# A change to a kernel

A Trainium2 kernel in raw Bass. Each change is traced through the code before it is run; then its result is given, and at the end why.

## The inputs

From the reference program:

~~~python
kernel_name = 'mk_early_fusion_embed_d1_tok_img1024_r4_794f15'
~~~

The reference program's inputs, by name, type and shape:

~~~text
x: float32 [16, 3, 96, 96]
x_txt: int32 [16, 32]
L0_tok_W: float32 [256, 768]
L0_tok_b: float32 [256]
L0_txt_weight_l: float32 [32000, 128]
L0_txt_weight_r: float32 [128, 256]
L0_attn_W_q: float32 [256, 1024]
L0_attn_W_k: float32 [256, 1024]
L0_attn_W_v: float32 [256, 1024]
L0_attn_W_gate: float32 [256, 1024]
L0_attn_b_gate: float32 [1024]
L0_attn_W_o: float32 [1024, 256]
L0_ffn_Wg: float32 [256, 8]
L0_ffn_W1: float32 [8, 256, 512]
L0_ffn_b1: float32 [8, 512]
L0_ffn_W2: float32 [8, 512, 256]
L0_ffn_b2: float32 [8, 256]
~~~

## The kernel

This version passes the check below. Parts that the changes do not touch are left out, as marked.

~~~python
from contextlib import ExitStack
import numpy as np
import concourse.bass as bass
from concourse import mybir
F32 = mybir.dt.float32
F32R = mybir.dt.float32r
I32 = mybir.dt.int32
U32 = mybir.dt.uint32
ALU = mybir.AluOpType
ACT = mybir.ActivationFunctionType
AX_X = mybir.AxisListType.X
P = 128
B, NP, NT = 16, 36, 32
T = NP + NT
TOK = B * T
D, PD = 256, 768
# ... lines 17 to 19 left out
HP = H // 2
E, FH = 8, 512
DC, PC, FC = D // P, PD // P, FH // P
HALF = TOK // 2
GB = 4
G = B // GB
# ... lines 26 to 40 left out
    end, at, parts = GT * (g + 1), 0, []
# ... lines 42 to 51 left out
RT = -(-TOK // P)
DUP = RT * P - TOK
PICKS = 2
# ... lines 55 to 67 stand in the diff
        cursor = [16512]
        def sb(name, shape, dt=F32, at=None):
            c = cursor if at is None else at
            t = nc.alloc_sbuf_tensor_at(name, shape, dt, offset=c[0])
            c[0] += -(-int(np.prod(shape[1:])) * 4 // 32) * 32
            assert c[0] <= nc.sbuf_usable_end
            return t
        hT = sb("hT", [P, DC, TOK])
        at_xn = cursor[0]
        xnhi = sb("xnhi", [P, DC, TOK], F32R)
# ... lines 78 to 84 stand in the diff
        ident = sb("ident", [P, P])
        mean_w = sb("mean_w", [P, P])
# ... lines 87 to 90 left out
        u_ok = sb("u_ok", [P, B])
        ok_col = sb("ok_col", [P, 1])
# ... lines 93 to 98 stand in the diff
        steps = sb("steps", [P, E, BN])
        block_start = sb("block_start", [P, NB])
        block_no = sb("block_no", [P, NB, E])
        place = sb("place", [P, P])
        row_no = sb("row_no", [P, RT, PICKS])
        ones_e = sb("ones_e", [P, E])
        spare_no = sb("spare_no", [P, NB])
        top = sb("top", [P, RT, E])
        topi = sb("topi", [P, RT, E], U32)
        low = sb("low", [P, RT, E])
# ... lines 109 to 112 left out
        before = sb("before", [P, E])
# ... lines 114 to 148 left out
        over = [start_w]
# ... lines 150 to 152 left out
        assert PICKS * RT * D <= E * WF
        w2 = sb("w2", [P, E, WF], at=over)
        b2 = sb("b2", [P, E, D], at=over)
        hrow = sb("hrow", [P, RT, D], at=over)
        at_place = sb("at_place", [P, A, P], F32R, at=over)
# ... lines 158 to 165 stand in the diff
        rstd_r = sb("rstd_r", [P, RT], at=over)
# ... lines 167 to 181 stand in the diff
        token = sb("token", [P, NB], at=over)
        spare = sb("spare", [P, NB], at=over)
# ... lines 184 to 196 left out
        over = [start]
# ... lines 198 to 206 left out
        ps = ctx.enter_context(nc.psum_tensor("ps", [P, 8, 512], F32))
# ... lines 208 to 214 left out
        def squares(c):
            return oT[:, DC * c:DC * (c + 1), 0:HALF]
        def rstd(c):
# ... lines 218 to 223 stand in the diff
            return (token0(r) + P - 1) // GT
        s_idx_in, s_idx, s_gath = sem("s_idx_in"), sem("s_idx"), sem("s_gath")
        s_emb_in = [sem(f"s_emb_in{i}") for i in range(EP + 1)]
        s_wr, s_wo, s_wg = sem("s_wr"), sem("s_wo"), sem("s_wg")
        s_const = sem("s_const")
        s_gt_mm, s_gt = sem("s_gt_mm"), sem("s_gt")
        s_patch_mm, s_text_mm, s_emb, s_txt = sem("s_patch_mm"), sem("s_text_mm"), sem("s_emb"), sem("s_txt")
        s_mean, s_xc, s_sq, s_var, s_std = sem("s_mean"), sem("s_xc"), sem("s_sq"), sem("s_var"), sem("s_std")
        s_rstd, s_xn, s_xnhi, s_xnlo = sem("s_rstd"), sem("s_xn"), sem("s_xnhi"), sem("s_xnlo")
        s_wload = [sem("s_wload0"), sem("s_wload1")]
        s_whi, s_wlo = sem("s_whi"), sem("s_wlo")
        s_proj, s_exp, s_u, s_scan, s_ku = sem("s_proj"), sem("s_exp"), sem("s_u"), sem("s_scan"), sem("s_ku")
        s_uok, s_qraw, s_a, s_qa = sem("s_uok"), sem("s_qraw"), sem("s_a"), sem("s_qa")
        s_vmm, s_vev, s_pmm, s_p, s_omm, s_o = (sem(n) for n in ("s_vmm", "s_vev", "s_pmm", "s_p", "s_omm", "s_o"))
        s_wv, s_wvhi, s_wvlo = sem("s_wv"), sem("s_wvhi"), sem("s_wvlo")
# ... lines 239 to 246 stand in the diff
        s_prob, s_exps, s_share, s_place, s_entry, s_tabmm, s_owner, s_tab = (
            sem(n) for n in ("s_prob", "s_exps", "s_share", "s_place", "s_entry", "s_tabmm", "s_owner", "s_tab"))
        s_w1, s_w2, s_bias, s_w1hi, s_w1lo, s_xthi = (
            sem(n) for n in ("s_w1", "s_w2", "s_bias", "s_w1hi", "s_w1lo", "s_xthi"))
        s_gx = [sem(f"s_gx{i}") for i in range(XG)]
        s_tx, s_xt, s_up, s_hb, s_th, s_hr, s_dn, s_yb = (
            sem(n) for n in ("s_tx", "s_xt", "s_up", "s_hb", "s_th", "s_hr", "s_dn", "s_yb"))
        s_gw, s_gset, s_gproj, s_gread, s_gterm, s_gbc, s_gdone = (
            sem(n) for n in ("s_gw", "s_gset", "s_gproj", "s_gread", "s_gterm", "s_gbc", "s_gdone"))
        s_link, s_link2, s_first, s_causal = sem("s_link"), sem("s_link2"), sem("s_first"), sem("s_causal")
        block = ctx.enter_context(nc.Block())
        def early(n, count):
            return isinstance(n, int) and n < count
        def proj_done(hp, mat, c):
# ... lines 261 to 267 stand in the diff
                return FIRST
            return {} if hp // 2 + 1 >= IT else ODD if hp % 2 else EVEN
        @block.sync
        def _(sp):
            sp.dma_start(idx_i[:], x_idx).then_inc(s_idx_in, 16)
            for i in range(EP):
                k = slice(i * PC // EP, (i + 1) * PC // EP)
                sp.dma_start(wtok[:, k], w_tok[:, k]).then_inc(s_emb_in[i], 16)
                sp.dma_start(pt[:, 0, k], patches[0, :, k]).then_inc(s_emb_in[i], 16)
# ... lines 277 to 289 stand in the diff
                sp.dma_start(wv[:], w_v[k]).then_inc(s_wv, 16)
            load_value_weights(1)
            for hp in range(1, HP):
                if hp + 1 < HP:
                    sp.wait_ge(s_wlo, hp)
                    sp.dma_start(wraw[(hp + 1) % 2][:], w_attn[hp + 1, :, 0:WA + 1]).then_inc(s_wload[(hp + 1) % 2], 16)
# ... lines 296 to 298 left out
                for e in (hp - 1,) if hp < HP - 1 else (hp - 1, hp):
                    sp.dma_start(w1[:, e], w_1[:, e]).then_inc(s_w1, 16)
            sp.wait_ge(s_ok, 1)
            in_range = sp.value_load(ok_sum[0:1, 0:1], min_val=0, max_val=P)
            with sp.If(in_range < P):
                with sp.Fori(0, HP) as hp:
                    sp.wait_ge(s_gdone, hp + 1)
                    sp.dma_start(gw[:], w_attn[bass.ds(hp, 1)].rearrange("o p n -> (o p) n")
                                 ).then_inc(s_gw, 16)
            sp.wait_ge(s_way, 1)
            sp.wait_ge(s_o, 4 * HP)
            sp.dma_start(w2[:], w_2).then_inc(s_w2, 16)
            sp.dma_start(b2[:], b_2.to_broadcast([P, E * D])).then_inc(s_bias, 16)
            for r in range(RT):
                sp.wait_ge(s_norm, r + 1)
                p0 = DUP if r == RT - 1 else 0
                for i in range(PICKS):
                    at = i * TOK + token0(r)
                    sp.dma_start(xrows[at + p0:at + P], xrow[p0:P, r]).then_inc(s_xrows, 16)
            sp.wait_ge(s_xrows, 16 * PICKS * RT)
            for i in range(NY):
                sp.wait_ge(s_scat[i], 16 * len(range(i, NB, NY)))
# ... lines 321 to 326 left out
            for n, (r0, r1) in enumerate(COMB):
                sp.wait_ge(s_comb, n + 1)
# ... lines 329 to 342 left out
        def _(pe):
# ... lines 344 to 353 left out
            def embed_text(c):
                if c == 0:
                    pe.wait_ge(s_const, 5)
                    pe.wait_ge(s_gath, 16 * G)
# ... lines 358 to 366 left out
            def mean(c):
                pe.wait_ge(s_emb, c + 1)
                pe.wait_ge(s_txt, c + 1)
# ... lines 370 to 374 left out
            def variance(c):
                pe.wait_ge(s_sq, c + 1)
                for j in range(2):
                    for m in range(DC):
# ... lines 379 to 384 stand in the diff
            def project(hp, par, mat, c):
                k = proj_slot(hp, mat, c)
# ... lines 387 to 389 left out
                three(pe, [ps[:, 2 * k + j, 0:GT] for j in range(2)], pairs).then_inc(s_proj, 1)
            def first_projections():
# ... lines 392 to 397 stand in the diff
                pe.wait_ge(s_wvlo, 1)
                first_values(0)
# ... lines 400 to 409 left out
            def value_tiles(j, bank):
                for q in range(2 if j < VC - 1 else 1):
                    r = 2 * j + q
                    w = P if r < VT - 1 else VTAIL
                    tok = slice(r * P, r * P + w)
# ... lines 415 to 435 left out
            def mix(a, par, g, bank=7):
                pe.wait_ge(s_p, 4 * a + g + 1)
                pe.wait_ge(s_vev, VC * (a // 2) + g + 2)
                if early(a, HP) and a == HP - 1 and g:
                    pe.wait_ge(s_o, 4 * a + g - 1)
                elif not (early(a, 1) and g == 0):
                    pe.wait_ge(s_o, 4 * a + g)
                new = GT * g
                for r, t0, t1, at in PARTS[g]:
                    for lo, hi in ((t0, min(new, t1)), (max(new, t0), t1)):
                        for h in range(2 if lo < hi else 0):
                            last = pe.matmul(ps[DK * h:DK * (h + 1), bank, lo - GT * g:hi - GT * g],
                                             vt[(a // 2) % 2][:, r, par * P + DK * h:par * P + DK * (h + 1)],
                                             pb[g % 2][:, h, at + lo - t0:at + hi - t0],
                                             start=r == 2 * g, stop=r == 2 * g + 2)
                    new = max(new, t1)
                last.then_inc(s_omm, 1)
            def pair_step(hp):
# ... lines 454 to 458 left out
                if early(hp, 2):
                    pe.wait_ge(s_exp, 2)
# ... lines 461 to 472 stand in the diff
                chunk(1)
                pe.wait_ge(s_exp, 2 * hp + 2)
                project(hp, par, KEY, 1)
                mix(hp - 1, 1 - par, 0)
# ... lines 477 to 490 left out
            embed_patches(1)
            embed_text(0)
# ... lines 493 to 502 stand in the diff
            mix(HP - 2, 0, G - 1)
            pe.wait_ge(s_okcol, 1)
            pe.wait_ge(s_vev, VC * IT)
# ... lines 506 to 521 stand in the diff
            pair_scores(HP - 1, 1, 0)
            out_part(1, 0, HP - 1)
            mix(HP - 1, 1, 0, bank=6)
            pair_scores(HP - 1, 1, 1)
            out_part(2, 0, 4)
# ... lines 527 to 534 left out
            def general():
                with pe.Fori(0, HP) as hp:
# ... lines 537 to 548 left out
                    with pe.Fori(0, T) as d:
                        pe.wait_ge(s_gterm, T * hp + d + 1)
# ... lines 551 to 555 left out
            pe.wait_ge(s_ok, 1)
            in_range = pe.value_load(ok_sum[0:1, 0:1], min_val=0, max_val=P)
# ... lines 558 to 654 stand in the diff
                    buf, count = b % XG, 16 * (b // XG + 1)
                pe.wait_ge(s_gx[buf], count)
                if not early(b, 2):
# ... lines 658 to 684 left out
            def down(b, par):
# ... lines 686 to 689 left out
                for j in range(FC):
                    last = pe.matmul(ps[:, 5 + par, 0:D], hr[par][:, j * P:(j + 1) * P],
                                     w2[:, bass.ds(e, 1), j * D:(j + 1) * D].rearrange("p o n -> p (o n)"),
                                     start=(j == 0), stop=(j == FC - 1))
                last.then_inc(s_dn, 1)
            def block_step(b, par, buf=None, count=None):
                up(b + 1, 1 - par)
# ... lines 697 to 710 stand in the diff
            pe.wait_ge(s_hrow, RT)
            turn_x(0, 0)
# ... lines 713 to 730 left out
        def _(act):
# ... lines 732 to 742 left out
            def deviation(c):
                act.wait_ge(s_var, c + 1)
                act.activation(banks(deviation_at(c)), slot(2 * c), ACT.Sqrt, bias=eps[:]).then_inc(s_std, 1)
            def split_stream(c):
                act.wait_ge(s_xn, c + 1)
                act.activation(xnhi[:, :, c * HALF:(c + 1) * HALF], xc[:, c], ACT.Copy).then_inc(s_xnhi, 1)
            def load_table(func):
                act.activation(warm[:], eps[:], func)
            def split_pair(hp, par, wload):
# ... lines 752 to 755 left out
                act.activation(bneg[par][:], wraw[par][:, WA:WA + 1], ACT.Copy, scale=-1.0).then_inc(s_whi, 1)
            def split_values(k):
# ... lines 758 to 760 left out
                act.activation(wvhi[:], wv[:], ACT.Copy).then_inc(s_wvhi, 1)
            def evacuate_gate(hp, par, c):
                tok = slice(c * HALF, (c + 1) * HALF)
                act.wait_ge(s_whi, hp + 1)
                act.wait_ge(s_proj, proj_done(hp, GATE, c))
                if not early(hp, 1):
                    act.wait_ge(s_scan, 2 * hp - 1 + c)
                later = u_g[:, tok].rearrange("p (b t) -> p b t", t=T)[:, :, 1:T]
                act.activation(u_g[:, tok].rearrange("p (j b t) -> p j b t", j=2, t=T)[:, :, :, 1:T],
                               slot(proj_slot(hp, GATE, c)).rearrange("p j (b t) -> p j b t", t=T)[:, :, :, 1:T],
                               ACT.Exp, bias=bneg[par][:], scale=-1.0).then_inc(s_exp, 1)
                act.wait_ge(s_exp, 2 * hp + 1 + c)
                act.activation(later, later, ACT.Copy, bias=1.0).then_inc(s_u, 1)
            def evacuate_q(hp, c):
# ... lines 775 to 777 left out
                act.activation(half(qraw, c), slot(proj_slot(hp, QUERY, c)), ACT.Copy).then_inc(s_qraw, 1)
            def evacuate_values(k, j, bank=6):
# ... lines 780 to 783 left out
                else:
                    act.activation(vt[k % 2][0:VTAIL, 2 * j], ps[0:VTAIL, bank, 0:VW], ACT.Copy).then_inc(s_vev, 1)
            def evacuate_o(a, g, bank=7):
                act.wait_ge(s_omm, 4 * a + g + 1)
                act.activation(oT[:, a, g * GT:(g + 1) * GT], ps[:, bank, 0:GT], ACT.Copy
                               ).then_inc(s_o, 1)
            def pair_step(hp):
                par, chunks = hp % 2, value_chunks(hp)
                def chunk(at):
# ... lines 793 to 801 stand in the diff
                evacuate_o(hp - 1, 0)
                chunk(2)
# ... lines 804 to 810 left out
            def split_expert(e):
                act.activation(w1hi[:, e], w1[:, e], ACT.Copy).then_inc(s_w1hi, 1)
            act.wait_ge(s_const, 4)
# ... lines 814 to 851 left out
            def general():
                with act.Fori(0, HP) as hp:
                    act.wait_ge(s_gw, 16 * hp + 16)
                    act.wait_ge(s_gdone, hp + 1)
                    act.activation(gneg[:], gw[:, WA:WA + 1], ACT.Copy, scale=-1.0).then_inc(s_gset, 1)
# ... lines 857 to 865 left out
            def relu(b, par):
# ... lines 867 to 871 left out
                for j in range(FC):
                    col = b1[:, bass.ds(e, 1), j:j + 1].rearrange("p o n -> p (o n)")
                    last = act.activation(hr[par][:, j * P:(j + 1) * P], ps[:, 3 + par, j * P:(j + 1) * P], ACT.Relu,
                                          bias=col)
                last.then_inc(s_hr, 1)
            load_table(ACT.Sqrt)
            def deviation_of(r):
                act.wait_ge(s_mom, r + 1)
# ... lines 880 to 924 stand in the diff
            act.wait_ge(s_owner, 1)
            act.wait_ge(s_bias, 32)
# ... lines 927 to 934 left out
        def _(dve):
            links = [0]
            def link(ins):
                links[0] += 1
                ins.then_inc(s_link, 1)
                dve.wait_ge(s_link, links[0])
# ... lines 941 to 948 left out
            def embed_text(c):
# ... lines 950 to 954 left out
                last.then_inc(s_txt, 1)
            def centre(c):
                dve.wait_ge(s_mean, c + 1)
                dve.wait_ge(s_emb, c + 1)
                dve.wait_ge(s_txt, c + 1)
# ... lines 960 to 965 stand in the diff
                dve.wait_ge(s_rstd, c + 1)
                dve.wait_ge(s_sq, c + 1)
                for m in range(DC):
                    last = dve.tensor_tensor(xc[:, c, m, :], xc[:, c, m, :], rstd(c), ALU.mult)
                last.then_inc(s_xn, 1)
            def split_stream(c):
                dve.wait_ge(s_xnhi, c + 1)
                tok = slice(c * HALF, (c + 1) * HALF)
                dve.tensor_tensor(xnlo[:, :, tok], xc[:, c], xnhi[:, :, tok].bitcast(F32), ALU.subtract
                                  ).then_inc(s_xnlo, 1)
            def scan(hp, c):
# ... lines 977 to 979 left out
                dve.tensor_tensor_scan(U[:, c * HALF:(c + 1) * HALF], u_g[:, c * HALF:(c + 1) * HALF], first[:],
                                       1.0, ALU.mult, ALU.add).then_inc(s_scan, 1)
            def decay_keys(hp, par, c):
# ... lines 983 to 986 left out
                dve.tensor_tensor(half(kU[par][:, 0:TOK], c), slot(proj_slot(hp, KEY, c)), half(U, c), ALU.mult).then_inc(s_ku, 1)
            def in_bounds(hp):
                dve.wait_ge(s_uok, hp + 1)
                dve.scalar_tensor_tensor(u_ok[:], U[:].rearrange("p (b t) -> p b t", t=T)[:, :, T - 1], U_LIMIT,
                                         u_ok[:], ALU.is_le, ALU.mult).then_inc(s_uok, 1)
# ... lines 992 to 995 left out
            def mask(a, g, bank=4):
# ... lines 997 to 1000 left out
                dve.tensor_tensor(pb[g % 2][:, :, 0:PW[g]].bitcast(U32), ps[:, bank:bank + 2, 0:PW[g]].bitcast(U32), keep,
                                  ALU.bitwise_and).then_inc(s_p, 1)
# ... lines 1003 to 1016 left out
            embed_text(0)
# ... lines 1018 to 1024 stand in the diff
            for i in range(2):
                dve.memset(kU[i][:, TOK:VT * P], 0.0)
                dve.memset(vt[i][VTAIL:P, VT - 1], 0.0)
            dve.wait_ge(s_const, 6)
            dve.tensor_scalar(causal[:].bitcast(I32), causal[:], -1.0, None, ALU.mult)
# ... lines 1030 to 1045 left out
            def general():
# ... lines 1047 to 1056 left out
                with dve.Fori(0, HP) as hp:
# ... lines 1058 to 1067 left out
                    with dve.Fori(0, T, 2) as d:
                        for i in range(2):
                            dve.tensor_tensor(gprod[:], gq[:], gk[i][:], ALU.mult).then_inc(s_gterm, 1)
# ... lines 1071 to 1075 left out
                            dve.wait_ge(s_gbc, T * hp + d + i + 1)
# ... lines 1077 to 1084 left out
            with dve.If(in_range < P):
                general()
# ... lines 1087 to 1093 stand in the diff
                link(dve.reciprocal(rstd_r[:, r:r + 1], std[:, r:r + 1]))
                dve.wait_ge(s_mom, r + 1)
# ... lines 1096 to 1108 stand in the diff
                dve.wait_ge(s_count, r + n)
                dve.wait_ge(s_pick, r + n)
                dve.tensor_tensor(rank_e[:, 0:PICKS * n], rank[:, a],
                                  pick[:, r:r + n].bitcast(F32).rearrange("p r i e -> p (r i) e"), ALU.mult
# ... lines 1113 to 1158 stand in the diff
            link(dve.tensor_reduce(blocks[:, 1:1 + E], more[:], AX_X, ALU.add))
            link(dve.tensor_tensor_scan(before[:], ones_e[:], blocks[:, 0:E], 0.0, ALU.mult, ALU.add))
            find_places(RT - 1, 1)
# ... lines 1162 to 1168 stand in the diff
                dve.tensor_tensor(in_block[:, a], block_start[:].unsqueeze(1).to_broadcast([P, RT, NB]),
                                  border[:, a].unsqueeze(2).to_broadcast([P, RT, NB]), ALU.is_equal).then_inc(s_entry, 1)
            link(dve.tensor_tensor(passed[:], before[:].unsqueeze(1).to_broadcast([P, NB, E]), block_no[:], ALU.is_le))
            link(dve.tensor_reduce(owner[:], passed[:], AX_X, ALU.add))
            dve.tensor_scalar(owner_i[:], owner[:], -1.0, None, ALU.add).then_inc(s_owner, 1)
            dve.wait_ge(s_tabmm, 1)
            dve.tensor_scalar(gather_u[:], ps[:, 6, 0:NB], -1.0, 0.0, ALU.add, ALU.max).then_inc(s_tab, 1)
            link(dve.tensor_copy(table[:], ps[:, 6, 0:NB]))
# ... lines 1177 to 1183 stand in the diff
                link(dve.reciprocal(rs[:, 0, :], rs[:, 0, :]))
                link(dve.tensor_tensor(pr[:], pr[:], rs[:, 0, :].unsqueeze(2).to_broadcast([P, RT, E]), ALU.mult))
                link(dve.tensor_tensor(rs[:, 1, :], pr[:, :, 0], pr[:, :, 1], ALU.add))
                link(dve.reciprocal(rs[:, 1, :], rs[:, 1, :]))
# ... lines 1188 to 1190 left out
            def copy_x(b, par):
# ... lines 1192 to 1194 left out
                dve.tensor_copy(xthi[par][:], ps[:, 7 * par, 0:D]).then_inc(s_xthi, 1)
# ... lines 1196 to 1245 left out
        def _(pool):
# ... lines 1247 to 1302 left out
            def scale_q(hp, par):
                for c in range(2):
# ... lines 1305 to 1308 left out
                    tok = slice(c * HALF, (c + 1) * HALF)
# ... lines 1310 to 1328 left out
            for e in range(E):
                pool.wait_ge(s_w1hi, e + 1)
                pool.tensor_tensor(w1lo[:, e], w1[:, e], w1hi[:, e].bitcast(F32), ALU.subtract).then_inc(s_w1lo, 1)
            def gather(b):
                if b >= XG:
                    pool.wait_ge(s_tx, b - XG + 1)
                pool.indirect_dma_start(out=xg[b % XG][:], out_offset=None, in_=xrows,
                                        in_offset=bass.IndirectOffsetOnAxis(ap=gather_u[:, b:b + 1], axis=0),
                                        bounds_check=PICKS * TOK - 1).then_inc(s_gx[b % XG], 16)
# ... lines 1338 to 1344 left out
            pool.wait_ge(s_xrows, 16 * PICKS * RT)
# ... lines 1346 to 1352 left out
def kernel(x, x_txt, L0_tok_W, L0_tok_b, L0_txt_weight_l, L0_txt_weight_r, L0_attn_W_q, L0_attn_W_k, L0_attn_W_v,
# ... lines 1354 to 1359 left out
    def rows(w, n):
        w = a(w)
        return w.reshape(n, P, w.shape[-1]).transpose(1, 0, 2)
# ... lines 1363 to 1365 left out
    arrays = {
        "x_idx": c(a(x_txt).reshape(G, P).T),
        "patches": c(runs.transpose(0, 3, 2, 1)),
        "w_tok": c(rows(a(L0_tok_W).T, PC)),
        "b_tok": c(a(L0_tok_b).reshape(DC, P).T),
        "w_l": c(a(L0_txt_weight_l)),
        "w_r": c(a(L0_txt_weight_r)),
# ... lines 1373 to 1378 stand in the diff
        "b_1": c(a(L0_ffn_b1).reshape(E, FC, P).transpose(2, 0, 1)),
        "b_2": a(L0_ffn_b2).reshape(1, E * D),
    }
    nc = bacc.Bacc("TRN2", target_bir_lowering=False, num_devices=1)
    ins = {n: nc.dram_tensor(n, v.shape, mybir.dt.from_np(v.dtype), kind="ExternalInput").ap()
           for n, v in arrays.items()}
    out = nc.dram_tensor("out", (TOK, D), F32, kind="ExternalOutput").ap()
    xrows = nc.dram_tensor("xrows", (PICKS * TOK, D), F32, kind="Internal").ap()
    yrows = nc.dram_tensor("yrows", (PICKS * TOK + NB * P, D), F32, kind="Internal").ap()
# ... lines 1388 to 1390 left out
~~~

## The check

Each version is built for the chip and then run in the instruction-level simulator with its race detector on. The run must end, and the outputs must be finite and agree with the reference within bounds. A version can fail by a data race, a semaphore race, a deadlock, NaN or inf, wrong values, a read of memory that it has not written, or a refusal by the build. The simulator fills memory that was never written with NaN and refuses most reads of bytes that still belong to an earlier tile. The race detector takes semaphore waits and drains, with what follows from them, as order. Queue order serves between TensorE's matmuls and transposes, except in the row-tile case below; on another engine it does not order a compute instruction's write after an earlier compute instruction's read, whatever the distance. It also counts as data races, when nothing orders them, two engines on one PSUM bank and 32-partition quadrant, reads included; two matmuls from different row tiles of one tiling mode into one bank and quadrant; and two Pool instructions in which different Q7 cores both read or both write the same 16 partitions, the cores being counted from each operand's start partition. A wait on an engine's compute instruction covers its earlier compute instructions. Most reads of SBUF or PSUM bytes last written under another tensor's name are refused, padding included.

## Change 1, to the kernel above

~~~diff
--- before.py
+++ after.py
@@ -55,13 +55,15 @@
 A = PICKS * RT
 NB = (PICKS * TOK - E) // P + E
 BN = -(-TOK // P)
-OPB = (0, 1, 2, 3, 5)
+OPB = (0, 1, 2, 3, 5, 4)
+OW = D + E
+LG = slice(P, P + E)
 XG = 3
 NY = 4
 COMB = ((0, 3), (3, 6), (6, 8), (8, 9))
 UNROLL = 2 * XG
 assert (NB - 6) % UNROLL == 0
-def build(nc, x_idx, patches, w_tok, b_tok, w_l, w_r, w_attn, w_v, w_o, w_gate, w_1, w_2, b_1, b_2, out, xrows, yrows):
+def build(nc, x_idx, patches, w_tok, b_tok, w_l, w_r, w_attn, w_v, w_o, w_ot, w_gate, w_1, w_2, b_1, b_2, out, xrows, yrows):
     with ExitStack() as ctx:
         def sem(name):
             return ctx.enter_context(nc.semaphore(name))
@@ -78,7 +80,7 @@
         xnlo = sb("xnlo", [P, DC, TOK], F32R)
         start_o = cursor[0]
         oT = sb("oT", [P, HP, TOK])
-        wo = sb("wo", [P, HP, D])
+        wo = sb("wo", [P, HP, OW])
         end_o = cursor[0]
         causal = sb("causal", [P, sum(PW)])
         first = sb("first", [P, HALF])
@@ -93,6 +95,7 @@
         ok_sum = sb("ok_sum", [1, 1], I32)
         b1 = sb("b1", [P, E, FC])
         wg = sb("wg", [P, DC, E])
+        own = sb("own", [P, DC, P + E])
         tri = sb("tri", [P, P], F32R)
         ones_m = sb("ones_m", [P, P], F32R)
         expert_no = sb("expert_no", [P, RT, PICKS, E])
@@ -158,8 +161,9 @@
         assert over[0] <= start_hi
         over = [at_xn]
         xrow = sb("xrow", [P, RT, D], at=over)
-        xT = [sb(f"xT{i}", [P, D], at=over) for i in range(2)]
         pick = sb("pick", [P, RT, PICKS, E], F32R, at=over)
+        prev = sb("prev", [P, RT, E], F32R, at=over)
+        pair_e = sb("pair_e", [P, E], at=over)
         spread = [sb(f"spread{i}", [P, 6], at=over) for i in range(2)]
         moments = sb("moments", [P, RT, 2], at=over)
         std = sb("std", [P, RT], at=over)
@@ -167,15 +171,13 @@
         shift = sb("shift", [P, RT], at=over)
         rank_e = sb("rank_e", [P, 2 * PICKS, E], at=over)
         rank_f = sb("rank_f", [P, A], at=over)
-        rank_i = sb("rank_i", [P, A], I32, at=over)
-        place_i = sb("place_i", [P, A], I32, at=over)
         place_of = sb("place_of", [P, A], at=over)
+        high = sb("high", [P, A], at=over)
         assert over[0] <= start_o
         over = [start_o]
         more = sb("more", [P, E, BN], at=over)
         base_e = sb("base_e", [P, A, E], at=over)
         base = sb("base", [P, A], at=over)
-        high = sb("high", [P, A], at=over)
         border = sb("border", [P, A], at=over)
         in_block = sb("in_block", [P, A, NB], F32R, at=over)
         table = sb("table", [P, NB], at=over)
@@ -218,6 +220,11 @@
             return oT[:, 2 * DC + c, 0:HALF]
         def deviation_at(c):
             return oT[:, 2 * DC + 2 + c, 0:HALF]
+        wot = oT[:, 0:4, HALF:HALF + 512]
+        def summed(r):
+            return ps[:, OPB[r % len(OPB)], 0:2 * (P + E)].rearrange("p (c n) -> p c n", n=P + E)[:, :, 0:P]
+        def gated(r):
+            return ps[:, OPB[r % len(OPB)], LG]
         def token0(r):
             return min(r * P, TOK - P)
         def last_group(r):
@@ -239,8 +246,8 @@
         s_okcol, s_okmm, s_ok, s_way = sem("s_okcol"), sem("s_okmm"), sem("s_ok"), sem("s_way")
         s_op, s_mom, s_std2, s_shift, s_norm, s_hrow = (
             sem(n) for n in ("s_op", "s_mom", "s_std2", "s_shift", "s_norm", "s_hrow"))
-        s_turn, s_xT, s_lgmm, s_pick, s_count, s_ranked = (
-            sem(n) for n in ("s_turn", "s_xT", "s_lgmm", "s_pick", "s_count", "s_ranked"))
+        s_pick, s_prev, s_count, s_ranked = (sem(n) for n in ("s_pick", "s_prev", "s_count", "s_ranked"))
+        s_wot, s_gmean, s_own, s_wogmm, s_wog = (sem(n) for n in ("s_wot", "s_gmean", "s_own", "s_wogmm", "s_wog"))
         s_xrows, s_out = sem("s_xrows"), sem("s_out")
         s_yin, s_comb = [sem(f"s_yin{i}") for i in range(len(COMB))], sem("s_comb")
         s_scat = [sem(f"s_scat{i}") for i in range(NY)]
@@ -261,7 +268,7 @@
             return MATS * c + mat + 1 if early(hp, 1) else 2 * MATS * hp + 2 * mat + c + 1
         def proj_slot(hp, mat, c):
             return {GATE: 0, KEY: 1, QUERY: 3}[mat] if early(hp, 1) else c
-        EVEN, ODD = {2: 0, 4: 1, 5: 2}, {3: 3, 5: 4}
+        EVEN, ODD = {3: 0, 4: 1, 5: 2}, {3: 3, 5: 4}
         FIRST = {1: 0, 2: 1, 3: 2, 4: 3, 5: 4}
         def value_chunks(hp):
             if hp == 1:
@@ -277,13 +284,16 @@
                 if i == 0:
                     sp.dma_start(wr[:], w_r).then_inc(s_wr, 16)
                     sp.dma_start(btok[:], b_tok).then_inc(s_wr, 16)
+                    sp.dma_start(wg[:], w_gate).then_inc(s_wg, 16)
             sp.dma_start(pt[:, 1], patches[1]).then_inc(s_emb_in[EP], 16)
             for hp in range(2):
                 sp.dma_start(wraw[hp][:], w_attn[hp, :, 0:WA + 1]).then_inc(s_wload[hp], 16)
                 if hp == 0:
                     sp.dma_start(wv[:], w_v[0]).then_inc(s_wv, 16)
-            sp.dma_start(wo[:], w_o).then_inc(s_wo, 16)
-            sp.dma_start(wg[:], w_gate).then_inc(s_wg, 16)
+            sp.dma_start(wot, w_ot).then_inc(s_wot, 16)
+            for m in range(DC):
+                o = m * (P + E)
+                sp.dma_start(wo[:, :, o:o + P], w_o[:, :, m * P:(m + 1) * P]).then_inc(s_wo, 16)
             sp.dma_start(b1[:], b_1).then_inc(s_bias, 16)
             def load_value_weights(k):
                 sp.wait_ge(s_wvlo, k)
@@ -379,6 +389,20 @@
                         last = pe.matmul(ps[:, 4 * c + j, 0:GT], mean_w[:], banks(squares(c)[:, m, :])[:, j, :],
                                          start=(m == 0), stop=(m == DC - 1))
                 last.then_inc(s_var, 1)
+            def gate_means():
+                pe.wait_ge(s_wg, 16)
+                pe.wait_ge(s_txt, 1)
+                for m in range(DC):
+                    last = pe.matmul(ps[:, 2, 0:E], mean_w[:], wg[:, m, :], start=(m == 0), stop=(m == DC - 1))
+                last.then_inc(s_gmean, 1)
+            def gate_of_heads():
+                pe.wait_ge(s_own, 1)
+                pe.wait_ge(s_wot, 16)
+                for a in range(HP):
+                    for m in range(DC):
+                        last = pe.matmul(ps[:, 2, (1 + a) * E:(2 + a) * E], wot[:, 2 * m + a // 4, a % 4 * P:(a % 4 + 1) * P],
+                                         own[:, m, P * (1 - m):P * (1 - m) + E], start=(m == 0), stop=(m == DC - 1))
+                last.then_inc(s_wogmm, 1)
             def keep_warm(n, bank):
                 for _ in range(n):
                     pe.matmul(ps[:, bank, :], mean_w[:], first[:, 0:512], start=True, stop=True)
@@ -392,6 +416,7 @@
                 pe.wait_ge(s_wlo, 1)
                 pe.wait_ge(s_xnlo, 1)
                 project(0, 0, GATE, 0)
+                pe.wait_ge(s_wog, 1)
                 project(0, 0, KEY, 0)
                 project(0, 0, QUERY, 0)
                 pe.wait_ge(s_std, 2)
@@ -461,12 +486,12 @@
                     pe.wait_ge(s_ku, 2)
                 pe.wait_ge(s_qraw, 2 * hp - 1)
                 project(hp, par, GATE, 0)
-                if not early(hp, 2):
-                    mix(hp - 2, par, G - 1)
                 pe.wait_ge(s_qraw, 2 * hp)
                 project(hp, par, GATE, 1)
                 if early(hp, 2):
                     pe.wait_ge(s_vev, VC)
+                else:
+                    mix(hp - 2, par, G - 1)
                 pair_scores(hp - 1, 1 - par, 0)
                 pe.wait_ge(s_exp, 2 * hp + 1)
                 project(hp, par, KEY, 0)
@@ -493,10 +518,12 @@
             embed_text(1)
             mean(0)
             mean(1)
+            gate_means()
             pe.wait_ge(s_const, 6)
             variance(0)
             variance(1)
-            keep_warm(7, 7)
+            keep_warm(3, 7)
+            gate_of_heads()
             first_projections()
             for hp in range(1, HP):
                 pair_step(hp)
@@ -506,16 +533,15 @@
             pe.matmul(ps[0:1, 6, 0:1], ok_col[:, 0:1], ones[:, 0:1], start=True, stop=True).then_inc(s_okmm, 1)
             def out_part(r, a0, a1):
                 tok, bank = slice(token0(r), token0(r) + P), OPB[r % len(OPB)]
-                if a0 == 0:
-                    if r >= len(OPB):
-                        pe.wait_ge(s_hrow, r - len(OPB) + 1)
-                    for m in range(DC):
-                        pe.matmul(ps[:, bank, m * P:(m + 1) * P], hT[:, m, tok], ident[:], start=(m == 0), stop=False)
+                if a0 == 0 and r >= len(OPB):
+                    pe.wait_ge(s_hrow, r - len(OPB) + 1)
                 for a in range(a0, a1):
-                    last = pe.matmul(ps[:, bank, 0:D], oT[:, a, tok], wo[:, a, :], start=False, stop=(a == HP - 1))
+                    last = pe.matmul(ps[:, bank, 0:OW], oT[:, a, tok], wo[:, a, :], start=(a == 0), stop=(a == HP - 1))
+                    for m in range(DC if a == 0 else 0):
+                        pe.matmul(ps[:, bank, m * P:m * P + P + E], hT[:, m, tok], own[:, m, :], start=False, stop=False)
                 if a1 == HP:
                     last.then_inc(s_op, 1)
-            pe.wait_ge(s_wo, 16)
+            pe.wait_ge(s_wo, 16 * DC)
             pe.wait_ge(s_qraw, 2 * HP)
             pe.wait_ge(s_o, 4 * (HP - 2) + 2)
             out_part(0, 0, HP - 1)
@@ -558,97 +584,52 @@
             with pe.If(in_range < P):
                 for r in range(4):
                     tok = slice(token0(r), token0(r) + P)
-                    pe.matmul(ps[:, OPB[r], 0:D], oT[:, 0, tok], wo[:, 0, :], start=False, stop=True)
+                    pe.matmul(ps[:, OPB[r], 0:OW], oT[:, 0, tok], wo[:, 0, :], start=False, stop=True)
                 general()
                 pe.wait_ge(s_way, 1)
                 for r in range(4):
                     out_part(r, 0, HP - 1)
-            def turn(r):
-                pe.wait_ge(s_norm, r + 1)
-                if r >= 1:
-                    pe.wait_ge(s_xT, r)
-                for m in range(DC):
-                    o = m * P
-                    last = pe.transpose(ps[:, 4, o:o + P], xrow[:, r, m * P:(m + 1) * P], ident[:])
-                last.then_inc(s_turn, 1)
-            def logits(r):
-                pe.wait_ge(s_xT, r + 1)
-                if r >= 1:
-                    pe.wait_ge(s_pick, r)
-                for m in range(DC):
-                    last = pe.matmul(ps[:, 6, r * E:(r + 1) * E], xT[r % 2][:, m * P:(m + 1) * P], wg[:, m, :],
-                                     start=(m == 0), stop=(m == DC - 1))
-                last.then_inc(s_lgmm, 1)
             def count(r):
                 pe.wait_ge(s_pick, r + 1)
+                if r >= 1:
+                    pe.wait_ge(s_prev, r)
                 if r >= 2:
                     pe.wait_ge(s_ranked, r - r % 2)
                 lo = PICKS * r * E
                 def add(matrix, moved, c0, c1, start, stop=False):
                     return pe.matmul(ps[:, 7, lo + c0 * E:lo + c1 * E], matrix[:], moved, start=start, stop=stop)
                 def all_of(q, i, c0, c1, start=False, stop=False):
-                    add(ones_m, pick[:, q, i:i + 1].to_broadcast([P, c1 - c0, E]), c0, c1, start, stop)
+                    return add(ones_m, pick[:, q, i:i + 1].to_broadcast([P, c1 - c0, E]), c0, c1, start, stop)
                 n = PICKS if r < RT - 1 else PICKS + 1
-                for q in range(r):
-                    for i in range(PICKS):
-                        all_of(q, i, 0, n, start=(q == i == 0))
-                if r == 0:
-                    add(tri, pick[:, r, 0:1], 0, 1, start=True, stop=True)
-                all_of(r, 0, 1, n, start=(r == 0))
-                if r == RT - 1:
+                if r > 0:
+                    add(ones_m, prev[:, r:r + 1].to_broadcast([P, n, E]), 0, n, True)
+                add(tri, pick[:, r], 0, PICKS, r == 0)
+                if n > PICKS:
                     all_of(r, 1, PICKS, n)
-                c0 = 1 if r == 0 else 0
-                add(tri, pick[:, r, c0:PICKS], c0, PICKS, False, stop=True).then_inc(s_count, 1)
-            pe.wait_ge(s_wg, 16)
+                all_of(r, 0, 1, n, stop=True).then_inc(s_count, 1)
             pe.wait_ge(s_const, 7)
             pe.wait_ge(s_o, 4 * HP)
             pe.wait_ge(s_p, 4 * HP)
             pe.wait_ge(s_way, 1)
             for r in range(4):
                 out_part(r, HP - 1, HP)
-            out_part(4, 0, 4)
-            turn(0)
-            out_part(4, 4, HP)
-            turn(1)
-            out_part(5, 0, 2)
-            logits(0)
-            turn(2)
-            out_part(5, 2, 4)
-            logits(1)
+            out_part(4, 0, HP)
             count(0)
-            out_part(5, 4, HP)
-            turn(3)
             count(1)
-            out_part(6, 0, 2)
-            logits(2)
-            out_part(6, 2, 4)
-            turn(4)
-            logits(3)
+            out_part(5, 0, HP)
             count(2)
-            out_part(6, 4, HP)
             count(3)
-            out_part(7, 0, 2)
-            turn(5)
-            logits(4)
-            out_part(7, 2, 4)
-            logits(5)
+            out_part(6, 0, HP)
             count(4)
+            out_part(7, 0, 4)
+            count(5)
             out_part(7, 4, HP)
-            turn(6)
-            count(5)
-            out_part(8, 0, 2)
-            logits(6)
-            out_part(8, 2, 4)
-            turn(7)
             count(6)
-            out_part(8, 4, 6)
-            logits(7)
-            out_part(8, 6, HP)
+            out_part(8, 0, 4)
             count(7)
-            pe.wait_ge(s_hrow, 6)
-            keep_warm(1, 0)
-            turn(8)
-            logits(8)
+            out_part(8, 4, HP)
+            pe.wait_ge(s_hrow, 4)
+            keep_warm(1, 3)
             count(8)
             def turn_x(b, par, buf=None, count=None):
                 if isinstance(b, int):
@@ -697,14 +678,14 @@
                 turn_x(b + 2, par, buf, count)
                 turn_h(b, par)
                 down(b - 1, 1 - par)
-            keep_warm(3, 0)
+            keep_warm(3, 3)
             for a in range(A):
                 if a % RT == 0:
                     pe.wait_ge(s_entry, a // RT + 1)
                 pe.wait_ge(s_place, a + 1)
                 last = pe.matmul(ps[:, 6, 0:NB], at_place[:, a, :], in_block[:, a], start=(a == 0), stop=(a == A - 1))
             last.then_inc(s_tabmm, 1)
-            keep_warm(4, 0)
+            keep_warm(4, 3)
             pe.wait_ge(s_owner, 1)
             pe.wait_ge(s_w1lo, E)
             pe.wait_ge(s_w2, 16)
@@ -793,9 +774,9 @@
                     if at in chunks:
                         evacuate_values(hp // 2 + 1, chunks[at])
                 evacuate_gate(hp, par, 0)
+                evacuate_gate(hp, par, 1)
                 if not early(hp, 2):
                     evacuate_o(hp - 2, G - 1)
-                evacuate_gate(hp, par, 1)
                 if hp + 1 < HP:
                     split_pair(hp + 1, 1 - par, 16 * ((hp + 1) // 2 + 1))
                 chunk(1)
@@ -880,45 +861,18 @@
                 act.activation(std[:, r:r + 1], moments[:, r, 1:2], ACT.Sqrt, bias=eps[:]).then_inc(s_std2, 1)
             def normalise_of(r):
                 act.wait_ge(s_shift, r + 1)
-                act.activation(xrow[:, r], ps[:, OPB[r % len(OPB)], 0:D], ACT.Identity, bias=shift[:, r:r + 1],
+                act.activation(xrow[:, r].rearrange("p (c n) -> p c n", n=P), summed(r), ACT.Identity, bias=shift[:, r:r + 1],
                                scale=rstd_r[:, r:r + 1]).then_inc(s_norm, 1)
             def keep_row(r):
-                act.activation(hrow[:, r], ps[:, OPB[r % len(OPB)], 0:D], ACT.Copy).then_inc(s_hrow, 1)
-            def keep_turned(r):
-                act.wait_ge(s_turn, r + 1)
-                if r >= 2:
-                    act.wait_ge(s_lgmm, r - 1)
-                act.activation(xT[r % 2][:], ps[:, 4, 0:D], ACT.Copy).then_inc(s_xT, 1)
+                act.activation(hrow[:, r].rearrange("p (c n) -> p c n", n=P), summed(r), ACT.Copy).then_inc(s_hrow, 1)
             deviation_of(0)
-            for r in range(4):
+            for r in range(RT):
                 if r < 3:
                     deviation_of(r + 1)
+                if r >= 4:
+                    deviation_of(r)
                 normalise_of(r)
                 keep_row(r)
-            keep_turned(0)
-            keep_turned(1)
-            deviation_of(4)
-            normalise_of(4)
-            keep_row(4)
-            keep_turned(2)
-            keep_turned(3)
-            deviation_of(5)
-            normalise_of(5)
-            keep_row(5)
-            keep_turned(4)
-            deviation_of(6)
-            normalise_of(6)
-            keep_row(6)
-            keep_turned(5)
-            keep_turned(6)
-            deviation_of(7)
-            normalise_of(7)
-            keep_row(7)
-            keep_turned(7)
-            deviation_of(8)
-            normalise_of(8)
-            keep_turned(8)
-            keep_row(8)
             load_table(ACT.Exp)
             act.wait_ge(s_prob, 1)
             act.activation(pr[:], low[:], ACT.Exp).then_inc(s_exps, 1)
@@ -960,6 +914,17 @@
                 for m in range(DC):
                     last = dve.tensor_tensor(banks(xc[:, c, m, :]), half(hT, c, (m,)), slot(2 * c), ALU.subtract)
                 last.then_inc(s_xc, 1)
+            def centre_gate():
+                dve.wait_ge(s_gmean, 1)
+                dve.wait_ge(s_const, 5)
+                for m in range(DC):
+                    dve.tensor_copy(own[:, m, E * m:E * m + P], ident[:])
+                    last = dve.tensor_tensor(own[:, m, P * (1 - m):P * (1 - m) + E], wg[:, m, :], ps[:, 2, 0:E], ALU.subtract)
+                last.then_inc(s_own, 1)
+            def keep_gate_of_heads():
+                dve.wait_ge(s_wogmm, 1)
+                dve.wait_ge(s_wo, 16 * DC)
+                dve.tensor_copy(wo[:, :, LG], ps[:, 2, E:(1 + HP) * E].rearrange("p (a e) -> p a e", e=E)).then_inc(s_wog, 1)
             def normalise(c):
                 dve.wait_ge(s_std, c + 1)
                 dve.reciprocal(rstd(c), deviation_at(c)).then_inc(s_rstd, 1)
@@ -1018,7 +983,9 @@
             embed_text(1)
             centre(0)
             centre(1)
+            centre_gate()
             normalise(0)
+            keep_gate_of_heads()
             split_stream(0)
             normalise(1)
             split_stream(1)
@@ -1087,7 +1054,7 @@
             dve.drain().then_inc(s_way, 1)
             def take_moments(r):
                 dve.wait_ge(s_op, r + 1)
-                link(dve.bn_stats(spread[r % 2][:], ps[:, OPB[r % len(OPB)], 0:D]))
+                link(dve.bn_stats(spread[r % 2][:], summed(r)))
                 dve.bn_aggr(moments[:, r], spread[r % 2][:]).then_inc(s_mom, 1)
             def scale_of(r):
                 dve.wait_ge(s_std2, r + 1)
@@ -1096,13 +1063,21 @@
                 dve.scalar_tensor_tensor(shift[:, r:r + 1], moments[:, r, 0:1], -1.0, rstd_r[:, r:r + 1],
                                          ALU.mult, ALU.mult).then_inc(s_shift, 1)
             def choose(r):
-                dve.wait_ge(s_lgmm, r + 1)
-                logits = ps[:, 6, r * E:(r + 1) * E]
-                link(dve.max(top[:, r, :], logits))
-                link(dve.max_index(topi[:, r, :], top[:, r, :], logits))
+                dve.wait_ge(s_op, r + 1)
+                link(dve.max(top[:, r, :], gated(r)))
+                link(dve.max_index(topi[:, r, :], top[:, r, :], gated(r)))
                 dve.tensor_tensor(pick[:, r], expert_no[:, r],
                                   topi[:, r, 0:PICKS].unsqueeze(2).to_broadcast([P, PICKS, E]), ALU.is_equal
                                   ).then_inc(s_pick, 1)
+            def add_up(r):
+                dve.wait_ge(s_pick, r + 1)
+                picks = pick[:, r].bitcast(F32)
+                if r == 0:
+                    dve.tensor_tensor(prev[:, 1], picks[:, 0], picks[:, 1], ALU.add).then_inc(s_prev, 1)
+                else:
+                    link(dve.tensor_tensor(pair_e[:], picks[:, 0], picks[:, 1], ALU.add))
+                    dve.wait_ge(s_prev, r)
+                    dve.tensor_tensor(prev[:, r + 1], prev[:, r].bitcast(F32), pair_e[:], ALU.add).then_inc(s_prev, 1)
             rank = ps[:, 7, 0:A * E].rearrange("p (a e) -> p a e", e=E)
             def find_places(r, n):
                 a = slice(PICKS * r, PICKS * (r + n))
@@ -1113,46 +1088,34 @@
                                   ).then_inc(s_ranked, n)
                 dve.wait_ge(s_ranked, r + n)
                 link(dve.tensor_reduce(rank_f[:, a], rank_e[:, 0:PICKS * n], AX_X, ALU.add))
-                link(dve.tensor_copy(rank_i[:, a], rank_f[:, a]))
-                link(dve.tensor_scalar(place_i[:, a], rank_i[:, a], P - 1, None, ALU.bitwise_and))
-                link(dve.tensor_copy(place_of[:, a], place_i[:, a]))
+                link(dve.tensor_scalar(high[:, a], rank_f[:, a], 0.5 - P / 2, P * 2.0 ** 23, ALU.add, ALU.add))
+                link(dve.tensor_scalar(high[:, a], high[:, a], P * 2.0 ** 23, None, ALU.subtract))
+                link(dve.tensor_tensor(place_of[:, a], rank_f[:, a], high[:, a], ALU.subtract))
                 for q in range(r, r + n):
                     for i in range(PICKS):
                         k = PICKS * q + i
                         dve.tensor_scalar(at_place[:, k, :], place[:], place_of[:, k:k + 1], row_no[:, q, i:i + 1],
                                           ALU.is_equal, ALU.mult).then_inc(s_place, 1)
             dve.wait_ge(s_const, 7)
-            take_moments(0)
-            take_moments(1)
-            scale_of(0)
-            take_moments(2)
-            scale_of(1)
-            take_moments(3)
-            scale_of(2)
-            scale_of(3)
-            take_moments(4)
-            scale_of(4)
-            choose(0)
-            choose(1)
-            take_moments(5)
-            scale_of(5)
+            def tile(r):
+                take_moments(r)
+                choose(r)
+                scale_of(r)
+                if r < RT - 1:
+                    add_up(r)
+            for r in range(4):
+                tile(r)
             find_places(0, 2)
-            choose(2)
-            choose(3)
-            take_moments(6)
-            scale_of(6)
+            tile(4)
             find_places(2, 2)
-            choose(4)
-            choose(5)
-            take_moments(7)
-            scale_of(7)
+            tile(5)
+            tile(6)
             find_places(4, 2)
-            choose(6)
-            choose(7)
-            take_moments(8)
-            scale_of(8)
+            tile(7)
             find_places(6, 2)
-            choose(8)
+            choose(RT - 1)
+            take_moments(RT - 1)
+            scale_of(RT - 1)
             total = ps[:, 7, A * E:(A + 1) * E].unsqueeze(2).to_broadcast([P, E, BN])
             dve.wait_ge(s_count, RT)
             link(dve.tensor_tensor(more[:], total, steps[:], ALU.is_gt))
@@ -1162,7 +1125,6 @@
             link(dve.tensor_tensor(base_e[:], before[:].unsqueeze(1).to_broadcast([P, A, E]),
                                    pick[:].bitcast(F32).rearrange("p r i e -> p (r i) e"), ALU.mult))
             link(dve.tensor_reduce(base[:], base_e[:], AX_X, ALU.add))
-            link(dve.tensor_tensor(high[:], rank_f[:], place_of[:], ALU.subtract))
             link(dve.scalar_tensor_tensor(border[:], base[:], float(P), high[:], ALU.mult, ALU.add))
             for i in range(PICKS):
                 a = slice(i * RT, (i + 1) * RT)
@@ -1177,7 +1139,8 @@
             link(dve.tensor_scalar(spare[:], table[:], 0.5, 1.0, ALU.is_lt, ALU.mult))
             link(dve.scalar_tensor_tensor(spare[:], spare_no[:], 1.0, spare[:], ALU.add, ALU.mult))
             dve.scalar_tensor_tensor(scatter_u[:], table[:], -1.0, spare[:], ALU.add, ALU.add).then_inc(s_tab, 1)
-            dve.tensor_tensor(low[:], top[:], top[:, :, 0:1].to_broadcast([P, RT, E]), ALU.subtract).then_inc(s_prob, 1)
+            link(dve.tensor_tensor(low[:], top[:], top[:, :, 0:1].to_broadcast([P, RT, E]), ALU.subtract))
+            dve.tensor_tensor(low[:], low[:], rstd_r[:].unsqueeze(2).to_broadcast([P, RT, E]), ALU.mult).then_inc(s_prob, 1)
             def weigh():
                 dve.wait_ge(s_exps, 1)
                 link(dve.tensor_reduce(rs[:, 0, :], pr[:], AX_X, ALU.add))
@@ -1373,6 +1336,7 @@
         "w_attn": np.concatenate(mats, axis=2),
         "w_v": c(a(L0_attn_W_v).reshape(DC, P, IT, VW).transpose(2, 1, 0, 3)),
         "w_o": c(rows(L0_attn_W_o, HP)),
+        "w_ot": c(rows(a(L0_attn_W_o).T, DC).reshape(P, 4, 512)),
         "w_gate": c(rows(L0_ffn_Wg, DC)),
         "w_1": c(a(L0_ffn_W1).reshape(E, DC, P, FH).transpose(2, 0, 1, 3).reshape(P, E, WF)),
         "w_2": c(a(L0_ffn_W2).reshape(E, FC, P, D).transpose(2, 0, 1, 3).reshape(P, E, WF)),
~~~

### Trace

1. The diff, in order:
   - `OPB` gains bank 4. `OW` = 264 and `LG` = columns 128:136.
   - `wo` widens to [P,8,264]. `own` [P,2,136] is new.
   - `xT`, `rank_i` and `place_i` go. `prev` and `pair_e` arrive, and `high` moves to the `at_xn` region.
   - `wot` is a view of `oT`, and `summed`/`gated` are views of the output banks.
   - `s_turn`, `s_xT` and `s_lgmm` go. `s_prev`, `s_wot`, `s_gmean`, `s_own`, `s_wogmm` and `s_wog` arrive.
   - `EVEN` moves key 2 to 3, and the loads are reordered.
   - PE gains `gate_means` and `gate_of_heads`. `mix(hp - 2)` moves, `out_part` and `count` are rewritten, and turns and logits go.
   - ACT swaps two evacuations and loops over the rows.
   - DVE gains `centre_gate`, `keep_gate_of_heads` and `add_up`. `find_places` gets new place arithmetic and `low` is scaled by `rstd_r`.
   - The host adds `w_ot`.

2. Layout. For m=0, `own` holds ident at 0:128 and gate at 128:136. For m=1 it holds gate at 0:8 and ident at 8:136. `out_part` writes m*128 to m*128+136, that is 0:136 and 128:264. The residual therefore lands in 0:128 and 136:264, and both gate parts add in 128:136. `summed` takes 0:128 and 136:264, which matches. The a=0 matmul starts over 0:264 before the `own` matmuls add, so every column has a fresh base.

3. Gate algebra. `gate_means` gives the column mean of `wg`, and the centred gate makes raw h give the centred logit. Its positive factor `rstd_r` leaves the choice unchanged and is restored in `low`. `w_ot` has index 2m + a//4 after the reshape, as `gate_of_heads` reads it. The values agree.

4. Does bank 2 collide? `mean(1)` has waited for `s_emb` 2 and `s_txt` 2 before `gate_means`. DVE reads after `s_gmean`, PE writes again after `s_own`, DVE reads after `s_wogmm`, and KEY (slot 1, banks 2 and 3) waits for `s_wog`. `variance` uses banks 0, 1, 4 and 5, and `keep_warm` uses bank 7. Each handover has a wait.

5. Who writes `wot`? A DMA does, counted by `s_wot` 16, into `oT` columns 544:1056, while squares and deviations stay in 0:544. ACT's later `oT` writes wait for `s_omm`, which follows the PE reads. `wo` columns come from two DMAs (`s_wo` 32) and DVE's `LG` copy is disjoint. Aliases from the left-out lines before the embedding cannot be judged. SBUF growth at the cursor is 256 + 1088 bytes, and the total cannot be formed.

6. Does the pair-step move deadlock? PE now does GATE 0, GATE 1, then `mix(hp - 2)`. ACT does gate 0, gate 1, then `evacuate_o(hp - 2, G - 1)`. The orders match, and `value_chunks` serves both sides. No cycle shows.

7. Output banks. Row 5 uses bank 4 after `s_p` 32. Row 6 reuses bank 0 after `s_hrow` 1, and row 8 reuses bank 2 after `s_hrow` 3. DVE's `choose(r)` precedes `scale_of(r)`, whose `s_shift` ACT awaits, so ACT and DVE do not share the bank and `s_hrow` covers both readers. `keep_warm(1, 3)` waits for `s_hrow` 4, and bank 3 belongs to row 3 alone.

8. `count`. Row 0: tri starts 16 columns, then ones times pick 0 adds to the second pick's columns. Row 4: `prev[4]` starts both, then tri, then pick 0. Row 8: n=3, and column group 2 gets prev, pick 1 and pick 0, the total. `add_up` makes `prev[1]` from row 0 through `prev[8]` from row 7, and `count(r)` waits for `s_prev` r. `find_places(0, 2)` needs count 2, which follows `out_part(4)`. Count 2 then needs ranked 2. `find_places(4, 2)` needs count 6, whose picks come from `tile(5)`, earlier. The chain runs through.

9. Place arithmetic. The old code took `rank & 127`. The new lines are `tensor_scalar(high, rank_f, 0.5 - P / 2, P * 2.0 ** 23, ALU.add, ALU.add)`, a subtract of the same constant, and `place_of = rank_f - high`. The constant is 2^30. Is rounding to multiples of 128 assured? Spacing of fp32 is 128 only at and above 2^30. Just below it the spacing is 64. The Trainium skill states that VectorE computes in fp32.

10. Numbers:
    - Rank 200: 136.5 + 2^30 rounds to +128, so high is 128 and place 72. Right.
    - Rank 100: 36.5 rounds to 0, so place is 100. Right.
    - Rank 40: -23.5 lies below 2^30, where the candidates are -64 and 0. It goes to 0, so place is 40. Right.
    - Rank 31: -32.5 is nearer -64, so high is -64 and place 95, where the old result was 31.
    - Rank 0: -63.5 goes to -64, so place is 64.

    A wider internal value would not help, since the sum is stored in the fp32 tile `high`. Ranks 0 to 31 of every expert in use are wrong.

11. Consequence. `border = base * 128 + high` becomes a multiple of 128 less 64. `in_block` tests it for equality with `block_start`. With 128-token blocks those starts are multiples of 128 (their filling line is left out, but the old `high` was always such a multiple). Such picks match no block and add nothing to the table matmul, so their table entries stay 0.

12. A zero table entry becomes spare: `gather_u` clamps to row 0 and `scatter_u` goes to a spare row past PICKS*TOK. The rows of `yrows` for the missing picks are then never scattered. `yrows` is Internal DRAM with no printed initial write. The combine stage loads pick rows after the scatters (`s_scat`, `s_yin`), so the NaN fill reaches the weighted sum. The semaphore counts are unaffected, so the run does not stop earlier.

13. Weighing. The banks, waits and counts trace clean. The rounding fault occurs on every schedule, because the first picks of an expert always have small ranks. Up to 32 picks per expert lose their expert row. The expected symptom is NaN from unwritten `yrows`. Finite wrong values are the alternative if those bytes hold something else.

Verdict before the run: it produces NaN or inf (chance of passing: 5 in 100).

### Result

The version produced NaN or inf.

~~~text
NonfiniteError: yrows has 37888 nan elements, 38.54166666666667%
~~~

## Trying a fix

Steps 9 to 12 found this fault. The message's 37888 NaN elements are 148 rows of 256; its percentage makes the read 98304 elements, the 384 rows of `COMB` group (0, 3). Ranks 0 to 31, mostly early tokens, were never scattered there.

~~~diff
--- before.py
+++ after.py
@@ -1089,6 +1089,6 @@
                 dve.wait_ge(s_ranked, r + n)
                 link(dve.tensor_reduce(rank_f[:, a], rank_e[:, 0:PICKS * n], AX_X, ALU.add))
-                link(dve.tensor_scalar(high[:, a], rank_f[:, a], 0.5 - P / 2, P * 2.0 ** 23, ALU.add, ALU.add))
-                link(dve.tensor_scalar(high[:, a], high[:, a], P * 2.0 ** 23, None, ALU.subtract))
+                link(dve.tensor_scalar(high[:, a], rank_f[:, a], 0.5 - P / 2, P * 1.5 * 2.0 ** 23, ALU.add, ALU.add))
+                link(dve.tensor_scalar(high[:, a], high[:, a], P * 1.5 * 2.0 ** 23, None, ALU.subtract))
                 link(dve.tensor_tensor(place_of[:, a], rank_f[:, a], high[:, a], ALU.subtract))
                 for q in range(r, r + n):
~~~

The constant 1.5 * 2^30 is exact in fp32 and lies inside the range whose spacing is 128, so both signs round to multiples of 128. Rank 0 gives high 0, rank 127 gives 0 and rank 128 gives 128, with no ties. Counts and space stay as they were. What remains is the final comparison: a near-tie in the folded gate logits could change a pick, or the newly reached combine could show a hidden fault. Chance of passing: 88 in 100.

The patched version passed the check.

The pass confirms that the constant was the fault and that the check reaches no second one; the patched version was not run on a chip. The patch cures the fault and gives up nothing: both lines of the new place arithmetic stay, without added order. No other printed line rounds this way. Tying the 384 rows to `COMB` group (0, 3) is a likely reading, since the combine's loads are left out.

## Why change 1 failed

The deciding rule is fp32 rounding of the printed constants: the spacing is 128 from 2^30 up to 2^31, but 64 just below 2^30. The Trainium skill's page on VectorE gives fp32 as its compute format. Before the change, `ALU.bitwise_and` with `P - 1` on `rank_i` took the place exactly, with no rounding to rely on. A chip would be harmed too: the picks are lost, and stale DRAM would be read (not run).

The trace in hindsight. Steps 9 and 10 decided it, by working ranks 31 and 0 below 2^30, and they hold. Step 12's "the NaN fill reaches the weighted sum" goes further than the message, which names `yrows` itself; the stop likely came at a load. Step 11 rested on the unprinted fill of `block_start`, and step 12 on the unprinted combine and scatter. The NaN in `yrows` fits both. Step 13's doubt between NaN and finite values is settled as NaN. Step 5's open aliases and space total are settled for the simulator by the patched version, which differs only in the constant.

To carry over. When integer masking is replaced by adding and subtracting a large fp32 constant, test the smallest inputs: if the added offset can be negative, a constant at a power of two halves the spacing below it.
